# A change to a kernel

A Trainium2 kernel in raw Bass. Each change is traced through the code before it is run; then its result is given, and at the end why.

## The kernel

This version passes the check below. Parts that the changes do not touch are left out, as marked.

~~~python
from contextlib import ExitStack
import concourse.bass as bass
from concourse import mybir
P = 128
F32, F16, I32 = mybir.dt.float32, mybir.dt.float16, mybir.dt.int32
ALU = mybir.AluOpType
ACT = mybir.ActivationFunctionType
AX = mybir.AxisListType.X
EPS = 1e-5
WINDOW = 64
SLOTS = 13
BASES = 8
OH = 6
SLOT_ROWS = 256
U = 2
LOW = 64
XN_SCALE = 1024.0
EXPONENT = 0x7F800000
def build_gnn_moe(nc, x, src, dst, gcn_W, gcn_b, lin_W, lin_b, gate_W, gate_b, bn_gamma, bn_beta,
                  Wr, br, ln_g, ln_b, W1, b1, W2, b2, out):
    N, D = x.shape
    E, _, H = W1.shape
    EDGES = src.shape[0]
    NT = -(-N // P)
    NPAD = NT * P
    KD, KH = D // P, H // P
    LAST = N - (NT - 1) * P
    BODY = 2 * SLOTS
    ET = BODY * 2 * E
    ROWS = ET // 4
    FULL = EDGES // (4 * P)
    TAIL = EDGES - FULL * 4 * P
    XG = (NT - 1) // 4
    CH = 400
    NCH = NPAD // CH
    ST = (2 * N + E * (SLOT_ROWS - 1)) // SLOT_ROWS
    SC = ST * SLOT_ROWS // P
    NB = ST // U
    HIGH = NPAD // LOW
    DUMP = 2 * NPAD
    EW = E * KD * H
# ... lines 42 to 45 left out
    CB = CG + E * KD
    CV = CB + E * KD
    PROWS = CV + 5 * KD
    t_dram = nc.dram_tensor("message_table", (NPAD, 2 * D), F16, kind="Internal").ap()
    xnT_dram = nc.dram_tensor("xnT_table", (P, KD, NPAD), F32, kind="Internal").ap()
    dinv_dram = nc.dram_tensor("dinv_row", (NT, P), F32, kind="Internal").ap()
    xn_dram = nc.dram_tensor("token_table", (NPAD, 2 * D), F16, kind="Internal").ap()
    y_dram = nc.dram_tensor("expert_rows", (DUMP + SC * P, D), F32, kind="Internal").ap()
    with ExitStack() as ctx:
        def sb(name, shape, dt):
            return ctx.enter_context(nc.sbuf_tensor(name, shape, dt))
        def sem(name):
            return ctx.enter_context(nc.semaphore(name))
        WALL = sb("WALL", [P, 4 * EW], F16)
# ... lines 60 to 63 left out
        mask_lo = WALL[:, 0:LOW * ET].rearrange("p (k t) -> p k t", t=ET)
        mask_hi = WALL[:, LOW * ET:(LOW + HIGH) * ET].rearrange("p (k t) -> p k t", t=ET)
        brow = WALL[0:1, 3 * EW:3 * EW + 2 * H].bitcast(F32)
        A = sb("A", [P, KD * NPAD], F32)
        B = sb("B", [P, KD * NPAD], F32)
        R = sb("R", [P, SLOTS * D], F32)
        S = sb("S", [P, KD * H], F32)
        AT = A[:].rearrange("p (k n) -> p k n", k=KD)
        BT = B[:].rearrange("p (k n) -> p k n", k=KD)
        BR = B[:].rearrange("p (t d) -> p t d", d=D)
        RS = R[:].rearrange("p (s d) -> p s d", d=D)
# ... lines 75 to 87 left out
        lo16 = R[:, 3 * ET:3 * ET + ET // 2].bitcast(F16)
        hi16 = R[:, 3 * ET + ET // 2:4 * ET].bitcast(F16)
        XN = [RS[:, 7, :], RS[:, 8, :]]
        XS = [RS[:, 9, :], RS[:, 10, :]]
        TS = [RS[:, 11, :], RS[:, 12, :]]
        TH = [RS[:, 0, :].bitcast(F16), RS[:, 1, :].bitcast(F16)]
# ... lines 94 to 96 left out
        DX = S[:, KD * D:KD * D + KD * CH].rearrange("p (k n) -> p k n", k=KD)
# ... lines 98 to 101 left out
        iota = sb("iota", [P, P], F32)
# ... lines 103 to 115 left out
        wp2 = small[:, 6:7]
# ... lines 117 to 120 left out
        iota_p = small[:, 24:25]
        zsc, zinv = small[:, 27:28], small[:, 28:29]
# ... lines 123 to 127 left out
        svx = A[:, 22 * P:22 * P + 6 * NT].rearrange("p (t v) -> p t v", v=6)
# ... lines 129 to 132 left out
        HN = [RS[:, 0, :], RS[:, 1, :]]
        V = [RS[:, 2, :], RS[:, 3, :]]
        VT = [RS[:, 4, :], RS[:, 5, :]]
        XH = [RS[:, 6, :].bitcast(F16), RS[:, 7, :].bitcast(F16)]
        WrS = RS[:, 8, 0:KD * E].rearrange("p (k e) -> p k e", k=KD)
        brS = RS[:, 8, 16:16 + E]
        NE = NT * E
        def rt(i):
            return A[:, i * 256:i * 256 + NE].rearrange("p (t e) -> p t e", e=E)
        tri = A[:, 20 * 256:20 * 256 + P]
        valid = A[:, 21 * 256:21 * 256 + NT]
        far = A[:, 21 * 256 + 32:21 * 256 + 32 + NT]
        iota16 = A[:, 22 * 256:22 * 256 + P // 2].bitcast(F16)
        LO = [A[:, 22 * 256 + 64 + 64 * i:22 * 256 + 128 + 64 * i].bitcast(F16) for i in range(2)]
        V2 = [A[:, 23 * 256 + 64 * (1 + i):23 * 256 + 64 * (2 + i)].bitcast(F16)
              .rearrange("p (v t) -> p v t", v=2) for i in range(2)]
        wts = route[:, 0:2 * NT].rearrange("p (k t) -> p k t", k=2)
        gidx = route[:, 2 * NT:2 * NT + SC].bitcast(I32)
        sidx = route[:, 2 * NT + SC:2 * NT + 2 * SC].bitcast(I32)
        exp_i = route[:, 2 * NT + 2 * SC:2 * NT + 2 * SC + ST].bitcast(I32)
        g0 = 2 * NT + 2 * SC + ST
        gi = route[:, g0:g0 + 4].bitcast(I32)
        si = route[:, g0 + 4:g0 + 8].bitcast(I32)
        XT16 = [A[:, 512 * i:512 * (i + 1)].bitcast(F16).rearrange("p (v k t) -> p v k t", v=2, k=KD) for i in range(2)]
        HF = A[:, 1024:3072]
        HHI = A[:, 3072:4096].bitcast(F16)
        HLO = A[:, 4096:5120].bitcast(F16)
        XGr = [RS[:, i, :].bitcast(F16) for i in range(4)]
        Y = [RS[:, 4 + i, :] for i in range(4)]
        FIN = [A[:, 2048 * i:2048 * (i + 1)].rearrange("p (t k d) -> p t k d", t=4, k=2) for i in range(2)]
        def ps(name, shape, dt=F32):
            return ctx.enter_context(nc.psum_tensor(name, shape, dt))
        PH = ps("ph", [P, 2048])
        Q = [PH[:, 512 * i:512 * (i + 1)] for i in range(4)]
        G = [PH[:, 0:1024].rearrange("p (m n) -> p m n", m=KD), PH[:, 1024:2048].rearrange("p (m n) -> p m n", m=KD)]
        PA = [ps("pa0", [P, 512]), ps("pa1", [P, 512])]
        PB = ps("pb", [P, 512])
        P16 = ps("p16", [P, 1024], F16)
        MS = [PA[0], PA[1], Q[1], Q[2]]
        s_const0, s_const, s_pads = sem("const0"), sem("const"), sem("pads")
        s_edges, s_xlast, s_par, s_gcnw, s_linw = (sem(n) for n in ("edges", "xlast", "par", "gcnw", "linw"))
        s_x = [sem(f"xin{i}") for i in range(4)]
# ... lines 175 to 177 left out
        s_edges_done, s_masks, s_hist, s_degsq, s_dinv = (
            sem(n) for n in ("edges_done", "masks", "hist", "degsq", "dinv"))
        s_par_T, s_params, s_mean, s_sq = (sem(n) for n in ("par_T", "params", "mean", "sq"))
# ... lines 181 to 204 left out
        s_xh_st = [sem(f"xh_st{i}") for i in range(2)]
        s_tri, s_sh, s_exp, s_msum, s_cnt, s_onehots, s_perm, s_routed = (
            sem(n) for n in ("tri", "sh", "exp", "msum", "cnt", "onehots", "perm", "routed"))
        s_b2 = sem("b2")
        s_xg = [sem(f"xg{i}") for i in range(4)]
        s_sc = [sem(f"sc{i}") for i in range(4)]
        s_gcopy, s_xgT, s_xt, s_h1, s_gelu, s_hs, s_y, s_yr = (
            sem(n) for n in ("gcopy", "xgT", "xt", "h1", "gelu", "hs", "y", "yr"))
        s_yload = [sem(f"yload{i}") for i in range(2)]
        s_fin0, s_fin, s_out = sem("fin0"), sem("fin"), sem("out")
        block = ctx.enter_context(nc.Block())
        ds = bass.ds
        @block.sync
        def _(sp):
            sp.wait_ge(s_pads, 3)
# ... lines 220 to 223 left out
            for i in range(4):
                sp.dma_start(BR[:, i * XG:(i + 1) * XG, :],
                             x[i * XG * P:(i + 1) * XG * P, :].rearrange("(t p) d -> p t d", p=P)).then_inc(s_x[i], 16)
            sp.dma_start(BR[0:LAST, NT - 1, :], x[(NT - 1) * P:N, :]).then_inc(s_xlast, 16)
            sp.dma_start(gcnW, gcn_W.rearrange("(k p) n -> p k n", p=P)).then_inc(s_gcnw, 16)
            sp.dma_start(linWv, lin_W.rearrange("(k p) n -> p k n", p=P)).then_inc(s_linw, 16)
            def store_tile(t, i):
                sp.wait_ge(s_xTc, t + 1)
                sp.dma_start(xnT_dram[:, :, ds(t * P, P)], XS[i].rearrange("p (k n) -> p k n", k=KD)).then_inc(s_xs_st[i], 16)
                sp.wait_ge(s_tlo, t + 1)
                sp.dma_start(t_dram[ds(t * P, P), :], TH[i]).then_inc(s_t_st[i], 16)
# ... lines 235 to 256 left out
            for c in range(NCH // 2):
                sp.dma_start(R[:, 2 * c * CH:2 * (c + 1) * CH],
                             dinv_dram.rearrange("t p -> (t p)")[2 * c * CH:2 * (c + 1) * CH].rearrange("(a n) -> a n", a=1)
                             .to_broadcast([P, 2 * CH])).then_inc(s_dbc[c], 16)
            sp.wait_ge(s_h, NCH)
            sp.wait_ge(s_xpad2, 1)
            for i in range(4):
                sp.dma_start(BR[:, i * XG:(i + 1) * XG, :],
                             x[i * XG * P:(i + 1) * XG * P, :].rearrange("(t p) d -> p t d", p=P)).then_inc(s_xr[i], 16)
            sp.dma_start(BR[0:LAST, NT - 1, :], x[(NT - 1) * P:N, :]).then_inc(s_xr[4], 16)
            sp.dma_start(WrS, Wr.rearrange("(k p) e -> p k e", p=P)).then_inc(s_wr, 16)
            sp.dma_start(brS, br.rearrange("(a e) -> a e", a=1).to_broadcast([P, E])).then_inc(s_wr, 16)
            sp.dma_start(S[:], b2.rearrange("(a e) d -> a (e d)", a=1).to_broadcast([P, E * D])).then_inc(s_b2, 16)
            def store_token(t, i):
                sp.wait_ge(s_xlo, t + 1)
                sp.dma_start(xn_dram[ds(t * P, P), :], XH[i]).then_inc(s_xh_st[i], 16)
            with sp.Fori(0, NT // 2) as g:
                for i in range(2):
                    store_token(g * 2 + i, i)
            store_token(NT - 1, 0)
            for i in range(4):
                sp.wait_ge(s_sc[i], 16 * NB)
            def load_y(g, i):
                sp.dma_start(FIN[i], y_dram[ds(g * 8 * P, 8 * P), :].rearrange("(t p k) d -> p t k d", p=P, k=2)
                             ).then_inc(s_yload[i], 16)
            def store_out(g):
                sp.wait_ge(s_fin, g * 4 + 4)
                sp.dma_start(out[ds(g * 4 * P, 4 * P), :].rearrange("(t p) d -> p t d", p=P),
                             BR[:, ds(g * 4, 4), :]).then_inc(s_out, 16)
            load_y(0, 0)
            load_y(1, 1)
            for g in range(NT // 4 - 2):
                store_out(g)
                load_y(g + 2, g % 2)
            store_out(NT // 4 - 2)
            sp.dma_start(FIN[0][0:LAST, 0, :, :], y_dram[(NT - 1) * 2 * P:(NT - 1) * 2 * P + 2 * LAST, :]
                         .rearrange("(p k) d -> p k d", k=2)).then_inc(s_yload[0], 16)
            store_out(NT // 4 - 1)
            sp.wait_ge(s_fin, NT)
            sp.dma_start(out[(NT - 1) * P:N, :], BR[0:LAST, NT - 1, :]).then_inc(s_out, 16)
            sp.wait_ge(s_out, 16 * (NT // 4 + 1))
            for i in range(2):
                sp.wait_ge(s_t_st[i], 16)
        @block.gpsimd
        def _(pool):
            pool.memset(edge_d, N).then_inc(s_pads, 1)
            pool.memset(edge_s, N).then_inc(s_pads, 1)
            pool.memset(BR[:, NT - 1, :], 0.0).then_inc(s_pads, 1)
            pool.memset(ident[:], 0.0).then_inc(s_const0, 1)
            pool.memset(ones[:], 1.0).then_inc(s_const, 1)
# ... lines 307 to 313 left out
            pool.wait_ge(s_const0, 1)
            pool.affine_select(out=ident[:], in_=ident[:], compare_op=ALU.not_equal, fill=1.0, base=0,
                               pattern=[[-1, P]], channel_multiplier=1).then_inc(s_const, 1)
            pool.wait_ge(s_edges_done, 1)
            for half in range(2):
                a, b = half * ET // 2, (half + 1) * ET // 2
                for j in range(HIGH):
                    last = pool.tensor_scalar(mask_hi[:, j, a:b], hi16[:, a:b], float(j), None, ALU.is_equal)
                last.then_inc(s_hi_masks, 1)
            pool.wait_ge(s_t_st[0], 16 * (NT - NT // 2))
            pool.wait_ge(s_t_st[1], 16 * (NT // 2))
            pool.wait_ge(s_edges_done, 1)
            pool.wait_ge(s_tT, NT)
# ... lines 327 to 329 left out
            def gather_body(n0, c0, round0):
                for r in range(2):
                    pool.tensor_copy(idx_ring[:, r * SLOTS:(r + 1) * SLOTS],
                                     src_i[:, ds(c0 + r * SLOTS, SLOTS)]).then_inc(s_idx, 1)
                    pool.wait_ge(s_idx, round0 + (r + 1))
                    for j in range(SLOTS):
                        pool.wait_ge(s_msg, n0 + (r * SLOTS + j + 1))
                        pool.sem_inc(s_hold, 1)
                        pool.indirect_dma_start(
                            out=RS[:, j, :].bitcast(F16), out_offset=None, in_=t_dram[:, :],
                            in_offset=bass.IndirectOffsetOnAxis(ap=idx_ring[:, r * SLOTS + j:r * SLOTS + j + 1], axis=0),
                        ).then_inc(s_slot[j], 16)
# ... lines 342 to 349 left out
            def dx(c):
                pool.wait_ge(s_tanh, c + 1)
                pool.wait_ge(s_dxg, c + 1)
                pool.tensor_tensor(DX, AT[:, :, ds(c * CH, CH)], BT[:, :, ds(c * CH, CH)], ALU.subtract).then_inc(s_dx, 1)
# ... lines 354 to 356 left out
            pool.wait_ge(s_h, NCH)
            pool.memset(BR[:, NT - 1, :], 0.0).then_inc(s_xpad2, 1)
            pool.wait_ge(s_hn, NT)
            pool.affine_select(out=tri, in_=ones[:], compare_op=ALU.is_gt, fill=0.0, base=0,
# ... lines 361 to 368 left out
            pool.wait_ge(s_routed, 1)
            pool.wait_ge(s_xh_st[0], 16 * (NT - NT // 2))
            pool.wait_ge(s_xh_st[1], 16 * (NT // 2))
            def gather_x(n, i, count, first):
                if not first:
                    pool.wait_ge(s_xgT, n - 1)
                pool.tensor_copy(gi[:, 2 * i:2 * i + 2], gidx[:, ds(n * 2, 2)]).then_inc(s_gcopy, 1)
                pool.wait_ge(s_gcopy, count)
                pool.sem_inc(s_hold, 1)
                for h in range(2):
                    j = 2 * i + h
                    pool.indirect_dma_start(out=XGr[j], out_offset=None, in_=xn_dram[:, :],
                                            in_offset=bass.IndirectOffsetOnAxis(ap=gi[:, j:j + 1], axis=0)
                                            ).then_inc(s_xg[j], 16)
# ... lines 383 to 395 left out
            def turn(b, first, gathers):
                for i in range(U):
                    n = b * U + i
                    if i < gathers:
                        gather_x(n + 3, 1 - i, n * 2 + 4, False)
                        scatter_y(n, b, i, n * 2 + 5, first)
                    else:
                        scatter_y(n, b, i, n + ST + 1, first)
# ... lines 404 to 411 left out
        def _(act):
# ... lines 413 to 416 left out
            for v, n in rows:
                act.dma_start(prow[r0:r0 + n, :], v).then_inc(s_par, 16)
                r0 += n
            act.wait_ge(s_mean, 1)
            act.activation(nst[:, 3, :], nst[:, 2, :], ACT.Sqrt, bias=epst, scale=1.0 / D).then_inc(s_sq, 1)
            act.wait_ge(s_hist, 1)
# ... lines 423 to 429 left out
            def copy_xT(t, i, first):
                act.wait_ge(s_xT, t + 1)
                if not first:
                    act.wait_ge(s_xs_st[i], (t - i) * 8)
                    act.wait_ge(s_xw, t - 1)
                act.activation(XS[i], Q[i][:, 0:D], ACT.Copy).then_inc(s_xTc, 1)
            def messages(t, i, first):
                act.wait_ge(s_xw, t + 1)
                if not first:
                    act.wait_ge(s_tT, t - 1)
                    act.wait_ge(s_tlo, t - 1)
                act.activation(TS[i], PA[i][:, 0:D], ACT.Copy, scale=nst[:, 5, ds(t, 1)]).then_inc(s_ts, 1)
                if not first:
                    act.wait_ge(s_t_st[i], (t - i) * 8)
                act.wait_ge(s_ts, t + 1)
                act.activation(TH[i][:, 0:D], TS[i], ACT.Copy).then_inc(s_thi, 1)
# ... lines 446 to 475 left out
            def tanh(c):
                act.wait_ge(s_zs, c + 1)
                for m in range(KD):
                    last = act.activation(AT[:, m, ds(c * CH, CH)], AT[:, m, ds(c * CH, CH)], ACT.Tanh,
                                          bias=params[:, CV + m:CV + m + 1], scale=zinv)
                last.then_inc(s_tanh, 1)
# ... lines 482 to 493 left out
            def norm_tile(t, i, first):
                if not first:
                    act.wait_ge(s_hT, t - 1)
                for m in range(KD):
                    last = act.activation(HN[i][:, m * P:(m + 1) * P], AT[:, m, ds(t * P, P)], ACT.Identity,
                                          bias=bbi[:, m:m + 1], scale=bsc[:, m:m + 1])
                last.then_inc(s_hn, 1)
# ... lines 501 to 510 left out
            def token(t, i, first):
                act.wait_ge(s_vT, t + 1)
                if not first:
                    act.wait_ge(s_log, t - 1)
                act.activation(VT[i], PA[i][:, 0:D], ACT.Copy).then_inc(s_vTc, 1)
                if not first:
                    act.wait_ge(s_xh_st[i], (t - i) * 8)
                act.activation(XH[i][:, 0:D], V[i], ACT.Copy).then_inc(s_xhi, 1)
            for i in range(2):
# ... lines 520 to 547 left out
        def _(pe):
# ... lines 549 to 562 left out
            pe.transpose(PB[:, 0:PROWS], prow[0:PROWS, :], ident[0:PROWS, 0:PROWS]).then_inc(s_par_T, 1)
            pe.wait_ge(s_gmax, 1)
            pe.transpose(PA[0][0:1, 0:P], wam, ident[:]).then_inc(s_gmax_pe, 1)
            pe.wait_ge(s_gmax, 2)
            pe.matmul(PA[1][:, 0:1], ones[0:1, :], wamr[0:1, :], start=True, stop=True).then_inc(s_gmax_pe, 1)
            for half in range(2):
                pe.wait_ge(s_masks, (half + 1) * (LOW // 8))
                pe.wait_ge(s_hi_masks, half + 1)
                if half == 0:
                    pe.wait_ge(s_edges_done, 1)
                for t in range(half * ET // 2, (half + 1) * ET // 2):
                    mm = pe.matmul(Q[0][0:LOW, 0:HIGH], mask_lo[:, :, t], mask_hi[:, :, t],
                                   start=(t == 0), stop=(t == ET - 1))
            mm.then_inc(s_hist, 1)
            pe.wait_ge(s_gcnw, 16)
            def x_T(t, i, first):
                pe.wait_ge(s_xn, t + 1)
                if not first:
                    pe.wait_ge(s_xTc, t - 1)
                for k in range(KD):
                    last = pe.transpose(Q[i][:, k * P:(k + 1) * P], XN[i][:, k * P:(k + 1) * P], ident[:])
                last.then_inc(s_xT, 1)
            def times_gcn(t, i, first):
                pe.wait_ge(s_xTc, t + 1)
                if not first:
                    pe.wait_ge(s_ts, t - 1)
                for k in range(KD):
                    last = pe.matmul(PA[i][:, 0:D], XS[i][:, k * P:(k + 1) * P], gcnW[:, k, :],
                                     start=(k == 0), stop=(k == KD - 1))
                last.then_inc(s_xw, 1)
            def t_T(t, i, first):
                pe.wait_ge(s_ts, t + 1)
                if not first:
                    pe.wait_ge(s_z0, t - 1)
                for k in range(KD):
                    last = pe.transpose(Q[2 + i][:, k * P:(k + 1) * P], TS[i][:, k * P:(k + 1) * P], ident[:])
                last.then_inc(s_tT, 1)
# ... lines 600 to 622 left out
            def sums(n0, round0, step=None):
                for k in range(BODY):
# ... lines 625 to 628 left out
                    pe.wait_ge(s_oh, n0 + (k + 1))
                    pe.wait_ge(s_zadd, n0 + (k + (3 if k < BODY % 4 else 1)))
                    for m in range(KD):
                        for v in range(2):
# ... lines 633 to 640 left out
            def top(u):
                pe.wait_ge(s_w_am, u + 1)
                pe.transpose(PB[0:1, 128:256], wam, ident[:]).then_inc(s_w_amT, 1)
            def spread(u):
                pe.wait_ge(s_w_amr, u + 1)
                pe.matmul(PB[:, 256:257], ones[0:1, :], wamr[0:1, :], start=True, stop=True).then_inc(s_w_bc, 1)
# ... lines 647 to 676 left out
                def step(k):
                    if k == 9:
                        top(e + E)
                    if k == 12:
                        spread(e + E)
# ... lines 682 to 688 left out
            def gate(c, i, first):
                pe.wait_ge(s_tanh, c + 1)
                if not first:
                    pe.wait_ge(s_dxg, c)
                for m in range(KD):
                    for k in range(KD):
                        last = pe.matmul(G[i][:, m, 0:CH], gateW[:, k, m * P:(m + 1) * P],
                                         AT[:, k, ds(c * CH, CH)], start=(k == 0), stop=(k == KD - 1))
                last.then_inc(s_gate, 1)
# ... lines 698 to 702 left out
            def rows_of(t, i, first):
                pe.wait_ge(s_hn, t + 1)
                if not first:
                    pe.wait_ge(s_x2, t - 1)
                for k in range(KD):
                    last = pe.transpose(PA[i][:, k * P:(k + 1) * P], HN[i][:, k * P:(k + 1) * P], ident[:])
                last.then_inc(s_hT, 1)
# ... lines 710 to 716 left out
            def v_T(t, i, first):
                pe.wait_ge(s_v, t + 1)
                if not first:
                    pe.wait_ge(s_vTc, t - 1)
                for k in range(KD):
                    last = pe.transpose(PA[i][:, k * P:(k + 1) * P], V[i][:, k * P:(k + 1) * P], ident[:])
                last.then_inc(s_vT, 1)
            def router(t, i):
                pe.wait_ge(s_vTc, t + 1)
                for k in range(KD):
                    last = pe.matmul(PB[:, ds(t * E, E)], VT[i][:, k * P:(k + 1) * P], WrS[:, k, :],
                                     start=(k == 0), stop=(k == KD - 1))
                last.then_inc(s_log, 1)
# ... lines 730 to 739 left out
            router(NT - 2, 1)
            router(NT - 1, 0)
            pe.wait_ge(s_msum, 1)
            pe.wait_ge(s_tri, 4)
            pe.matmul(Q[0][:, 0:NE], tri, rt(6).rearrange("p t e -> p (t e)"), start=True, stop=True)
            pe.matmul(Q[1][:, 0:NE], ones[:], rt(6).rearrange("p t e -> p (t e)"), start=True, stop=True).then_inc(s_cnt, 1)
            def place(g, first, last):
                for i in range(2):
                    pe.wait_ge(s_onehots, g * 2 + i + 1)
                    mm = pe.matmul(Q[2][:, 0:2 * SC], LO[i], V2[i].rearrange("p v t -> p (v t)"),
                                   start=first and i == 0, stop=last and i == 1)
                    mm.then_inc(s_perm, 1)
            place(0, True, False)
            with pe.Fori(1, NT - 1) as g:
                place(g, False, False)
            place(NT - 1, False, True)
            pe.wait_ge(s_routed, 1)
            def tokens_T(n, b, i, first):
                for h in range(2):
                    pe.wait_ge(s_xg[2 * i + h], (b + 1) * 16)
                if not first:
                    pe.wait_ge(s_xt, n)
                for h in range(2):
                    for q in range(4):
                        last = pe.transpose(P16[:, q * SLOT_ROWS + h * P:q * SLOT_ROWS + (h + 1) * P],
                                            XGr[2 * i + h][:, q * P:(q + 1) * P], ident16[:])
                last.then_inc(s_xgT, 1)
# ... lines 767 to 780 left out
            def down(n, e, first):
                if not first:
                    pe.wait_ge(s_yr, n * 2)
                for half in range(2):
                    pe.wait_ge(s_hs, n * 4 + 2 * (half + 1))
                    for c in range(half * KH // 2, (half + 1) * KH // 2):
                        for hv, w in ((HHI, W2hi), (HHI, W2lo), (HLO, W2hi)):
# ... lines 788 to 793 left out
            def expert(n):
                return pe.value_load(exp_i[0:1, ds(n, 1)], min_val=0, max_val=E - 1)
            def turn(b, first, last):
                before = None if first else expert(b * U - 1)
                es = [expert(b * U + i) for i in range(U)]
                for i in range(U):
                    n = b * U + i
                    if not (last and i == U - 1):
                        tokens_T(n + 1, b if i < U - 1 else b + 1, 1 - i, False)
                    up(n, es[i], i, first and i == 0)
                    if i or not first:
                        down(n - 1, es[i - 1] if i else before, first)
# ... lines 806 to 812 left out
        def _(dve):
            made = [0]
            def link(ins):
                made[0] += 1
                ins.then_inc(s_dve, 1)
                dve.wait_ge(s_dve, made[0])
# ... lines 819 to 831 left out
            def tiles_of(v):
                return v.rearrange("p (q c) -> p q c", c=4)
            def rows4(q):
                return q[:, 0:ET].rearrange("p (c q) -> p q c", c=4)
# ... lines 836 to 855 left out
            dve.tensor_copy(ident16[:], ident[:])
            def combine(sv):
                m_e, q_e, m_o, q_o = (sv[:, :, v:v + 1].rearrange("p t a -> p (t a)") for v in (1, 2, 4, 5))
                dve.tensor_tensor(nst[:, 0, :], m_e, m_o, ALU.add)
                dve.tensor_tensor(nst[:, 2, :], q_e, q_o, ALU.add)
                link(dve.tensor_tensor(nst[:, 1, :], m_e, m_o, ALU.subtract))
                link(dve.tensor_tensor(nst[:, 1, :], nst[:, 1, :], nst[:, 1, :], ALU.mult))
                dve.tensor_scalar(nst[:, 0, :], nst[:, 0, :], 0.5, None, ALU.mult)
                return dve.scalar_tensor_tensor(out=nst[:, 2, :], in0=nst[:, 1, :], scalar=D / 4.0, in1=nst[:, 2, :],
                                                op0=ALU.mult, op1=ALU.add)
            for i in range(4):
                dve.wait_ge(s_x[i], 16)
                with dve.Fori(i * XG, (i + 1) * XG) as t:
                    dve.bn_stats(svx[:, ds(t, 1), :].rearrange("p a v -> p (a v)"),
                                 BR[:, ds(t, 1), :].rearrange("p a d -> p (a d)"))
            dve.wait_ge(s_xlast, 16)
            link(dve.bn_stats(svx[:, NT - 1, :], BR[:, NT - 1, :]))
            combine(svx).then_inc(s_mean, 1)
            for half in range(2):
                a, b = half * ET // 2, (half + 1) * ET // 2
                with dve.Fori(0, LOW // 8) as g:
                    for j in range(8):
                        last = dve.tensor_scalar(mask_lo[:, ds(g * 8 + j, 1), a:b].rearrange("p a t -> p (a t)"),
                                                 lo16[:, a:b], iota[:, ds(g * 8 + j, 1)], None, ALU.is_equal)
                    last.then_inc(s_masks, 1)
                if half == 0:
                    dve.wait_ge(s_gcnw, 16)
                    dve.tensor_reduce(wam, S[:, 0:KD * D], AX, ALU.max, apply_absolute_value=True).then_inc(s_gmax, 1)
                    dve.wait_ge(s_gmax_pe, 1)
                    dve.tensor_reduce(wamr[0:1, :], PA[0][0:1, 0:P], AX, ALU.max).then_inc(s_gmax, 1)
            dve.wait_ge(s_gmax_pe, 2)
            link(dve.tensor_scalar(wmax, PA[1][:, 0:1], 1e-30, None, ALU.max))
            link(dve.tensor_scalar(wp2.bitcast(I32), wmax.bitcast(I32), EXPONENT, None, ALU.bitwise_and))
            link(dve.reciprocal(zsc, wp2))
            dve.tensor_scalar(zinv, wp2, 2.0 ** 15 / (2 * D) and (2 * D) / 2.0 ** 15, None, ALU.mult)
            link(dve.tensor_scalar(zsc, zsc, 2.0 ** 15 / (2 * D), None, ALU.mult))
            dve.wait_ge(s_sq, 1)
            dve.reciprocal(nst[:, 6, :], nst[:, 3, :]).then_inc(s_sq, 1)
            dve.wait_ge(s_degsq, 1)
            link(dve.reciprocal(dinv[:], nst[:, 4, :]))
            dve.tensor_scalar(nst[:, 5, :], dinv[:], zsc, None, ALU.mult).then_inc(s_dinv, 1)
            dve.wait_ge(s_sq, 2)
            def xn_tile(t, i, first):
                if not first:
                    dve.wait_ge(s_xT, t - 1)
                dve.tensor_scalar(XN[i], BR[:, ds(t, 1), :].rearrange("p a d -> p (a d)"), nst[:, 0, ds(t, 1)],
                                  nst[:, 6, ds(t, 1)], ALU.subtract, ALU.mult).then_inc(s_xn, 1)
            def t_low(t, i, first):
                dve.wait_ge(s_thi, t + 1)
                dve.tensor_tensor(TH[i][:, D:2 * D], TS[i], TH[i][:, 0:D], ALU.subtract).then_inc(s_tlo, 1)
            def z0_tile(t, i):
                dve.wait_ge(s_tT, t + 1)
                dve.tensor_copy(AT[:, :, ds(t * P, P)],
                                Q[2 + i][:, 0:D].rearrange("p (k n) -> p k n", k=KD)).then_inc(s_z0, 1)
# ... lines 910 to 927 left out
            def onehot(n0, c0, k):
                dve.wait_ge(s_msg, n0 + (SLOTS - OH + 1 + k))
                dve.tensor_scalar(oh[:, k % OH, :], iota_w[:], dst_rel[:, ds(c0 + k, 1)], None, ALU.is_equal).then_inc(s_oh, 1)
            def add(n0, base, k):
                dve.wait_ge(s_msg, n0 + (SLOTS + k + 1))
                dve.wait_ge(s_zadd, n0 + (k + 4))
                z = AT[:, :, ds(base, WINDOW)]
                dve.tensor_tensor(z, z, MS[k % 4][:, 0:KD * WINDOW].rearrange("p (m w) -> p m w", m=KD),
                                  ALU.add).then_inc(s_zadd, 1)
# ... lines 937 to 951 left out
            def row_max(u):
                dve.wait_ge(s_w_amT, u + 1)
                dve.tensor_reduce(wamr[0:1, :], PB[0:1, 128:256], AX, ALU.max).then_inc(s_w_amr, 1)
            def scale(u):
                dve.wait_ge(s_w_bc, u + 1)
                dve.tensor_scalar(wmax, PB[:, 256:257], 1e-30, None, ALU.max).then_inc(s_w_sc0, 1)
                dve.wait_ge(s_w_sc0, u * 3 + 1)
                dve.tensor_scalar(wp2.bitcast(I32), wmax.bitcast(I32), EXPONENT, None, ALU.bitwise_and).then_inc(s_w_sc0, 1)
                dve.wait_ge(s_w_sc0, u * 3 + 2)
                dve.reciprocal(wmax, wp2).then_inc(s_w_sc0, 1)
                dve.wait_ge(s_w_sc0, u * 3 + 3)
            def low_part(u, dest, hi):
                dve.wait_ge(s_w_hi, u + 1)
                dve.scalar_tensor_tensor(out=dest, in0=S[:], scalar=wsc, in1=hi, op0=ALU.mult,
                                         op1=ALU.subtract).then_inc(s_w_lo, 1)
# ... lines 967 to 1016 left out
            with dve.If(npass > 1):
                with dve.Fori(1, npass) as w:
                    dve.wait_ge(s_zadd, w * ET + 4)
                    dve.tensor_scalar(iota_w[:], iota_w[:], float(WINDOW), None, ALU.add).then_inc(s_passb, 1)
                    dve.tensor_scalar(base_i[:, :, 0:BODY], base_i[:, :, 0:BODY], float(WINDOW), float(NPAD - WINDOW), ALU.add,
                                      ALU.min).then_inc(s_passb, 1)
# ... lines 1023 to 1035 left out
            def mix(c, i):
                h = AT[:, :, ds(c * CH, CH)]
                dve.wait_ge(s_sig, c + 1)
                dve.wait_ge(s_dx, c + 1)
                dve.tensor_tensor(h, DX, G[i][:, :, 0:CH],
                                  ALU.mult).then_inc(s_dxg, 1)
                dve.wait_ge(s_dxg, c + 2)
                dve.tensor_tensor(h, h, BT[:, :, ds(c * CH, CH)], ALU.add).then_inc(s_mix, 1)
                dve.wait_ge(s_mix, c + 1)
                dve.tensor_scalar(h, h, 0.0, None, ALU.max).then_inc(s_h, 1)
                dve.wait_ge(s_h, c + 1)
            def node_stats(c, n):
                for m in range(KD):
                    last = dve.bn_stats(bsv[:, m, ds(c, 1), :].rearrange("p a v -> p (a v)"), AT[:, m, ds(c * CH, n)])
                return last
# ... lines 1051 to 1066 left out
            def x2_tile(t, i):
                v = BR[:, ds(t, 1), :].rearrange("p a d -> p (a d)")
                dve.wait_ge(s_hT, t + 1)
                dve.tensor_tensor(v, v, PA[i][:, 0:D], ALU.add).then_inc(s_x2, 1)
                dve.wait_ge(s_x2, t + 1)
                return dve.bn_stats(svh[:, ds(t, 1), :].rearrange("p a v -> p (a v)"), v)
# ... lines 1073 to 1078 left out
            link(x2_tile(NT - 1, 0))
            combine(svh).then_inc(s_var, 1)
            dve.wait_ge(s_sq1, 1)
            link(dve.reciprocal(nst[:, 6, :], nst[:, 3, :]))
# ... lines 1083 to 1088 left out
            def token(t, i, first):
                if not first:
                    dve.wait_ge(s_vT, t - 1)
                    dve.wait_ge(s_xlo, t - 1)
                dve.tensor_scalar(V[i], BR[:, ds(t, 1), :].rearrange("p a d -> p (a d)"), nst[:, 0, ds(t, 1)],
                                  nst[:, 7, ds(t, 1)], ALU.subtract, ALU.mult).then_inc(s_v, 1)
            def token_low(t, i):
                dve.wait_ge(s_xhi, t + 1)
                dve.tensor_tensor(XH[i][:, D:2 * D], V[i], XH[i][:, 0:D], ALU.subtract).then_inc(s_xlo, 1)
# ... lines 1098 to 1108 left out
            def bc_e(v):
                return v.rearrange("p (t a) -> p t a", a=1).to_broadcast([P, NT, E])
            def bc_t(v, n=E):
                return v.rearrange("p (a e) -> p a e", a=1).to_broadcast([P, NT, n])
# ... lines 1113 to 1115 left out
            TOT, INC, SL, TMP = rt(7), rt(8), rt(9), rt(10)
# ... lines 1117 to 1128 left out
            def choose(one, best, index):
                link(dve.tensor_reduce(best, PR, AX, ALU.max))
                link(dve.tensor_tensor(EQ, PR, bc_e(best), ALU.is_equal))
                link(dve.scalar_tensor_tensor(out=EQ, in0=EQ, scalar=-float(E), in1=bc_t(iota[:, E:2 * E]),
                                              op0=ALU.mult, op1=ALU.add))
                link(dve.tensor_reduce(index, EQ, AX, ALU.min))
                link(dve.tensor_tensor(one, bc_t(iota[:, 0:E]), bc_e(index), ALU.is_equal))
# ... lines 1136 to 1174 left out
                link(dve.tensor_copy(posi.rearrange("p (t k) -> p t k", k=2)[:, :, k:k + 1],
                                     pos.rearrange("p (t a) -> p t a", a=1)))
            link(dve.tensor_scalar(pi2, posi, P - 1, None, ALU.bitwise_and))
            link(dve.tensor_copy(lane, pi2))
            link(dve.tensor_scalar(pi2, posi, P.bit_length() - 1, None, ALU.arith_shift_right))
            link(dve.tensor_copy(tile_of, pi2))
            def onehots(g, first):
                for i in range(2):
                    n = g * 2 + i
                    if not first:
                        dve.wait_ge(s_perm, n - 1)
                    dve.tensor_scalar(LO[i], iota16, lane[:, ds(n, 1)], None, ALU.is_equal)
                    dve.tensor_scalar(V2[i][:, 0, :], iota16[:, 0:SC], tile_of[:, ds(n, 1)], iota[:, ds(n + 1, 1)],
                                      ALU.is_equal, ALU.mult)
                    dve.tensor_scalar(V2[i][:, 1, :], iota16[:, 0:SC], tile_of[:, ds(n, 1)], iota_p,
                                      ALU.is_equal, ALU.mult).then_inc(s_onehots, 1)
            onehots(0, True)
            with dve.Fori(1, NT) as g:
                onehots(g, False)
            ef = rt(15).rearrange("p t e -> p (t e)")[:, 0:ST]
            link(dve.tensor_scalar(ef, iota[:, 0:ST], tend[:, 0:1], None, ALU.is_ge))
            for e in range(1, E):
                link(dve.scalar_tensor_tensor(out=ef, in0=iota[:, 0:ST], scalar=tend[:, e:e + 1], in1=ef,
                                              op0=ALU.is_ge, op1=ALU.add))
            dve.tensor_scalar(exp_i, ef, float(E - 1), None, ALU.min)
            dve.wait_ge(s_perm, 2 * NT)
            v1, lane_s = Q[2][:, 0:SC], Q[2][:, SC:2 * SC]
            sf = [rt(16 + a).rearrange("p t e -> p (t e)")[:, 0:SC] for a in range(4)]
            slot_id = A[:, 21 * 256 + 64:21 * 256 + 64 + SC]
            filled, vi, vh, tok = sf
            link(dve.tensor_scalar(filled, v1, 0.0, None, ALU.is_gt))
            link(dve.tensor_scalar(vi.bitcast(I32), v1, -1.0, 0.0, ALU.add, ALU.max))
# ... lines 1207 to 1219 left out
            def expert(n):
                return dve.value_load(exp_i[0:1, ds(n, 1)], min_val=0, max_val=E - 1)
            def result(n, e, b, i, first):
                for h in range(2):
                    j = 2 * i + h
                    if h == 0:
                        dve.wait_ge(s_y, n * 2 + 2)
                    if not first:
                        dve.wait_ge(s_sc[j], b * 16)
                    dve.scalar_tensor_tensor(out=Y[j], in0=PA[h][:, 0:D], scalar=sc2[:, ds(e, 1)],
                                             in1=b2bc[:, ds(e, 1), :].rearrange("p a d -> p (a d)"),
                                             op0=ALU.mult, op1=ALU.add).then_inc(s_yr, 1)
            def split(n, e, half, first):
                c0, c1 = half * KH // 2 * SLOT_ROWS, (half + 1) * KH // 2 * SLOT_ROWS
                dve.wait_ge(s_gelu, n * KH + (half + 1) * KH // 2)
                if not first:
                    dve.wait_ge(s_y, n * 2 + (half - 1))
                dve.tensor_scalar(HHI[:, c0:c1], HF[:, c0:c1], shs[:, ds(e, 1)], None, ALU.mult).then_inc(s_hs, 1)
                dve.wait_ge(s_hs, n * 4 + (2 * half + 1))
                dve.scalar_tensor_tensor(out=HLO[:, c0:c1], in0=HF[:, c0:c1], scalar=shs[:, ds(e, 1)],
                                         in1=HHI[:, c0:c1], op0=ALU.mult, op1=ALU.subtract).then_inc(s_hs, 1)
            def step(n, e, before, b, i, first_tile, first_turn):
                split(n, e, 0, first_tile)
                if not first_tile:
                    result(n - 1, before, b, 1 - i, first_turn)
                split(n, e, 1, first_tile)
# ... lines 1246 to 1254 left out
            result(ST - 1, expert(ST - 1), NB - 1, 1, False)
            def final(t, y, rows):
                o = BR[0:rows, ds(t, 1), :].rearrange("p a d -> p (a d)")
                dve.scalar_tensor_tensor(out=o, in0=y[0:rows, 0, :], scalar=wts[0:rows, 0, ds(t, 1)], in1=o,
                                         op0=ALU.mult, op1=ALU.add).then_inc(s_fin0, 1)
                dve.wait_ge(s_fin0, t + 1)
                dve.scalar_tensor_tensor(out=o, in0=y[0:rows, 1, :], scalar=wts[0:rows, 1, ds(t, 1)], in1=o,
                                         op0=ALU.mult, op1=ALU.add).then_inc(s_fin, 1)
            with dve.Fori(0, NT // 8) as g:
                for i in range(2):
                    dve.wait_ge(s_yload[i], (g + 1) * 16)
                    for a in range(4):
                        final(g * 8 + i * 4 + a, FIN[i][:, a], P)
            dve.wait_ge(s_yload[0], (NT // 8 + 1) * 16)
            final(NT - 1, FIN[0][:, 0], LAST)
_INS = ['x', 'src', 'dst', 'L0_gnn_gcn_W', 'L0_gnn_gcn_b', 'L0_gnn_lin_W', 'L0_gnn_lin_b', 'L0_gnn_gate_W',
        'L0_gnn_gate_b', 'L0_gnn_bn_gamma', 'L0_gnn_bn_beta', 'L0_ffn_Wr', 'L0_ffn_br', 'L0_ffn_ln_g', 'L0_ffn_ln_b',
        'L0_ffn_W1', 'L0_ffn_b1', 'L0_ffn_W2', 'L0_ffn_b2']
def kernel(**inputs):
    import numpy as _np
    import concourse.bacc as _bacc
# ... lines 1276 to 1279 left out
    for name in _INS:
        a = _np.ascontiguousarray(inputs[name])
        arrays[f"in_{name}"] = a
        args.append(nc.dram_tensor(f"in_{name}", a.shape, _mybir.dt.from_np(a.dtype), kind="ExternalInput").ap())
    args.append(nc.dram_tensor("out_0", inputs["x"].shape, _mybir.dt.float32, kind="ExternalOutput").ap())
# ... lines 1285 to 1288 left out
~~~

## The check

Each version is built for the chip and then run in the instruction-level simulator with its race detector on. The run must end, and the outputs must be finite and agree with the reference within bounds. A version can fail by a data race, a semaphore race, a deadlock, NaN or inf, wrong values, a read of memory that it has not written, or a refusal by the build. The simulator fills memory that was never written with NaN and refuses most reads of bytes that still belong to an earlier tile. The race detector takes semaphore waits and drains, with what follows from them, as order. Queue order serves between TensorE's matmuls and transposes, except in the row-tile case below; on another engine it does not order a compute instruction's write after an earlier compute instruction's read, whatever the distance. It also counts as data races, when nothing orders them, two engines on one PSUM bank and 32-partition quadrant, reads included; two matmuls from different row tiles of one tiling mode into one bank and quadrant; and two Pool instructions in which different Q7 cores both read or both write the same 16 partitions, the cores being counted from each operand's start partition. A wait on an engine's compute instruction covers its earlier compute instructions. Most reads of SBUF or PSUM bytes last written under another tensor's name are refused, padding included.

## Change 1, to the kernel above

~~~diff
--- before.py
+++ after.py
@@ -10,6 +10,7 @@
 WINDOW = 64
 SLOTS = 13
 BASES = 8
+PART = 10
 OH = 6
 SLOT_ROWS = 256
 U = 2
@@ -143,9 +144,9 @@
         valid = A[:, 21 * 256:21 * 256 + NT]
         far = A[:, 21 * 256 + 32:21 * 256 + 32 + NT]
         iota16 = A[:, 22 * 256:22 * 256 + P // 2].bitcast(F16)
-        LO = [A[:, 22 * 256 + 64 + 64 * i:22 * 256 + 128 + 64 * i].bitcast(F16) for i in range(2)]
-        V2 = [A[:, 23 * 256 + 64 * (1 + i):23 * 256 + 64 * (2 + i)].bitcast(F16)
-              .rearrange("p (v t) -> p v t", v=2) for i in range(2)]
+        LO = R[:, 0:NT * P].bitcast(F16).rearrange("p (t n) -> p t n", n=P)
+        V2 = A[:, 0:2 * NT * SC].bitcast(F16).rearrange("p (v t n) -> p v t n", v=2, n=SC)
+        lt16 = A[:, 22 * 256 + 64:22 * 256 + 64 + 2 * NT].bitcast(F16).rearrange("p (v t) -> p v t", v=2)
         wts = route[:, 0:2 * NT].rearrange("p (k t) -> p k t", k=2)
         gidx = route[:, 2 * NT:2 * NT + SC].bitcast(I32)
         sidx = route[:, 2 * NT + SC:2 * NT + 2 * SC].bitcast(I32)
@@ -159,7 +160,7 @@
         HLO = A[:, 4096:5120].bitcast(F16)
         XGr = [RS[:, i, :].bitcast(F16) for i in range(4)]
         Y = [RS[:, 4 + i, :] for i in range(4)]
-        FIN = [A[:, 2048 * i:2048 * (i + 1)].rearrange("p (t k d) -> p t k d", t=4, k=2) for i in range(2)]
+        FIN = [A[:, 2048 * i:2048 * (i + 1)].rearrange("p (t k d) -> p t k d", t=4, k=2) for i in range(3)]
         def ps(name, shape, dt=F32):
             return ctx.enter_context(nc.psum_tensor(name, shape, dt))
         PH = ps("ph", [P, 2048])
@@ -210,7 +211,7 @@
         s_sc = [sem(f"sc{i}") for i in range(4)]
         s_gcopy, s_xgT, s_xt, s_h1, s_gelu, s_hs, s_y, s_yr = (
             sem(n) for n in ("gcopy", "xgT", "xt", "h1", "gelu", "hs", "y", "yr"))
-        s_yload = [sem(f"yload{i}") for i in range(2)]
+        s_yload = [sem(f"yload{i}") for i in range(3)]
         s_fin0, s_fin, s_out = sem("fin0"), sem("fin"), sem("out")
         block = ctx.enter_context(nc.Block())
         ds = bass.ds
@@ -283,15 +284,15 @@
                 sp.wait_ge(s_fin, g * 4 + 4)
                 sp.dma_start(out[ds(g * 4 * P, 4 * P), :].rearrange("(t p) d -> p t d", p=P),
                              BR[:, ds(g * 4, 4), :]).then_inc(s_out, 16)
-            load_y(0, 0)
-            load_y(1, 1)
-            for g in range(NT // 4 - 2):
+            for g in range(3):
+                load_y(g, g)
+            for g in range(NT // 4):
                 store_out(g)
-                load_y(g + 2, g % 2)
-            store_out(NT // 4 - 2)
-            sp.dma_start(FIN[0][0:LAST, 0, :, :], y_dram[(NT - 1) * 2 * P:(NT - 1) * 2 * P + 2 * LAST, :]
-                         .rearrange("(p k) d -> p k d", k=2)).then_inc(s_yload[0], 16)
-            store_out(NT // 4 - 1)
+                if g + 3 < NT // 4:
+                    load_y(g + 3, g % 3)
+                elif g + 3 == NT // 4:
+                    sp.dma_start(FIN[g % 3][0:LAST, 0, :, :], y_dram[(NT - 1) * 2 * P:(NT - 1) * 2 * P + 2 * LAST, :]
+                                 .rearrange("(p k) d -> p k d", k=2)).then_inc(s_yload[g % 3], 16)
             sp.wait_ge(s_fin, NT)
             sp.dma_start(out[(NT - 1) * P:N, :], BR[0:LAST, NT - 1, :]).then_inc(s_out, 16)
             sp.wait_ge(s_out, 16 * (NT // 4 + 1))
@@ -317,7 +318,7 @@
             pool.wait_ge(s_edges_done, 1)
             for half in range(2):
                 a, b = half * ET // 2, (half + 1) * ET // 2
-                for j in range(HIGH):
+                for j in range(HIGH // 2):
                     last = pool.tensor_scalar(mask_hi[:, j, a:b], hi16[:, a:b], float(j), None, ALU.is_equal)
                 last.then_inc(s_hi_masks, 1)
             pool.wait_ge(s_t_st[0], 16 * (NT - NT // 2))
@@ -566,7 +567,7 @@
             pe.wait_ge(s_gmax, 2)
             pe.matmul(PA[1][:, 0:1], ones[0:1, :], wamr[0:1, :], start=True, stop=True).then_inc(s_gmax_pe, 1)
             for half in range(2):
-                pe.wait_ge(s_masks, (half + 1) * (LOW // 8))
+                pe.wait_ge(s_masks, half + 1)
                 pe.wait_ge(s_hi_masks, half + 1)
                 if half == 0:
                     pe.wait_ge(s_edges_done, 1)
@@ -743,16 +744,12 @@
             pe.wait_ge(s_tri, 4)
             pe.matmul(Q[0][:, 0:NE], tri, rt(6).rearrange("p t e -> p (t e)"), start=True, stop=True)
             pe.matmul(Q[1][:, 0:NE], ones[:], rt(6).rearrange("p t e -> p (t e)"), start=True, stop=True).then_inc(s_cnt, 1)
-            def place(g, first, last):
-                for i in range(2):
-                    pe.wait_ge(s_onehots, g * 2 + i + 1)
-                    mm = pe.matmul(Q[2][:, 0:2 * SC], LO[i], V2[i].rearrange("p v t -> p (v t)"),
-                                   start=first and i == 0, stop=last and i == 1)
-                    mm.then_inc(s_perm, 1)
-            place(0, True, False)
-            with pe.Fori(1, NT - 1) as g:
-                place(g, False, False)
-            place(NT - 1, False, True)
+            for n in range(2 * NT):
+                if n % PART == 0:
+                    pe.wait_ge(s_onehots, n // PART + 1)
+                mm = pe.matmul(Q[2][:, 0:2 * SC].rearrange("p (v t) -> p v t", v=2), LO[:, n, :], V2[:, :, n, :],
+                               start=(n == 0), stop=(n == 2 * NT - 1))
+            mm.then_inc(s_perm, 1)
             pe.wait_ge(s_routed, 1)
             def tokens_T(n, b, i, first):
                 for h in range(2):
@@ -863,31 +860,29 @@
                 dve.tensor_scalar(nst[:, 0, :], nst[:, 0, :], 0.5, None, ALU.mult)
                 return dve.scalar_tensor_tensor(out=nst[:, 2, :], in0=nst[:, 1, :], scalar=D / 4.0, in1=nst[:, 2, :],
                                                 op0=ALU.mult, op1=ALU.add)
-            for i in range(4):
-                dve.wait_ge(s_x[i], 16)
-                with dve.Fori(i * XG, (i + 1) * XG) as t:
-                    dve.bn_stats(svx[:, ds(t, 1), :].rearrange("p a v -> p (a v)"),
-                                 BR[:, ds(t, 1), :].rearrange("p a d -> p (a d)"))
-            dve.wait_ge(s_xlast, 16)
-            link(dve.bn_stats(svx[:, NT - 1, :], BR[:, NT - 1, :]))
-            combine(svx).then_inc(s_mean, 1)
             for half in range(2):
                 a, b = half * ET // 2, (half + 1) * ET // 2
-                with dve.Fori(0, LOW // 8) as g:
-                    for j in range(8):
-                        last = dve.tensor_scalar(mask_lo[:, ds(g * 8 + j, 1), a:b].rearrange("p a t -> p (a t)"),
-                                                 lo16[:, a:b], iota[:, ds(g * 8 + j, 1)], None, ALU.is_equal)
-                    last.then_inc(s_masks, 1)
+                for j in range(LOW):
+                    dve.tensor_scalar(mask_lo[:, j, a:b], lo16[:, a:b], float(j), None, ALU.is_equal)
+                for j in range(HIGH // 2, HIGH):
+                    last = dve.tensor_scalar(mask_hi[:, j, a:b], hi16[:, a:b], float(j), None, ALU.is_equal)
+                last.then_inc(s_masks, 1)
                 if half == 0:
                     dve.wait_ge(s_gcnw, 16)
                     dve.tensor_reduce(wam, S[:, 0:KD * D], AX, ALU.max, apply_absolute_value=True).then_inc(s_gmax, 1)
                     dve.wait_ge(s_gmax_pe, 1)
                     dve.tensor_reduce(wamr[0:1, :], PA[0][0:1, 0:P], AX, ALU.max).then_inc(s_gmax, 1)
+            for t in range(NT):
+                if t % XG == 0:
+                    dve.wait_ge(s_x[t // XG] if t < 4 * XG else s_xlast, 16)
+                last = dve.bn_stats(svx[:, t, :], BR[:, t, :])
+            link(last)
+            combine(svx).then_inc(s_mean, 1)
             dve.wait_ge(s_gmax_pe, 2)
             link(dve.tensor_scalar(wmax, PA[1][:, 0:1], 1e-30, None, ALU.max))
             link(dve.tensor_scalar(wp2.bitcast(I32), wmax.bitcast(I32), EXPONENT, None, ALU.bitwise_and))
             link(dve.reciprocal(zsc, wp2))
-            dve.tensor_scalar(zinv, wp2, 2.0 ** 15 / (2 * D) and (2 * D) / 2.0 ** 15, None, ALU.mult)
+            dve.tensor_scalar(zinv, wp2, (2 * D) / 2.0 ** 15, None, ALU.mult)
             link(dve.tensor_scalar(zsc, zsc, 2.0 ** 15 / (2 * D), None, ALU.mult))
             dve.wait_ge(s_sq, 1)
             dve.reciprocal(nst[:, 6, :], nst[:, 3, :]).then_inc(s_sq, 1)
@@ -1178,26 +1173,27 @@
             link(dve.tensor_copy(lane, pi2))
             link(dve.tensor_scalar(pi2, posi, P.bit_length() - 1, None, ALU.arith_shift_right))
             link(dve.tensor_copy(tile_of, pi2))
-            def onehots(g, first):
-                for i in range(2):
-                    n = g * 2 + i
-                    if not first:
-                        dve.wait_ge(s_perm, n - 1)
-                    dve.tensor_scalar(LO[i], iota16, lane[:, ds(n, 1)], None, ALU.is_equal)
-                    dve.tensor_scalar(V2[i][:, 0, :], iota16[:, 0:SC], tile_of[:, ds(n, 1)], iota[:, ds(n + 1, 1)],
-                                      ALU.is_equal, ALU.mult)
-                    dve.tensor_scalar(V2[i][:, 1, :], iota16[:, 0:SC], tile_of[:, ds(n, 1)], iota_p,
-                                      ALU.is_equal, ALU.mult).then_inc(s_onehots, 1)
-            onehots(0, True)
-            with dve.Fori(1, NT) as g:
-                onehots(g, False)
+            link(dve.tensor_copy(lt16[:, 0, :], lane))
+            link(dve.tensor_copy(lt16[:, 1, :], tile_of))
+            def spread_to(v, n):
+                return v.rearrange("p (t a) -> p t a", a=1).to_broadcast([P, PART, n])
+            for c in range(2 * NT // PART):
+                r = slice(c * PART, (c + 1) * PART)
+                dve.tensor_tensor(LO[:, r, :], spread_to(lt16[:, 0, r], P),
+                                  iota16.rearrange("p (a n) -> p a n", a=1).to_broadcast([P, PART, P]), ALU.is_equal)
+                link(dve.tensor_tensor(V2[:, 1, r, :], spread_to(lt16[:, 1, r], SC),
+                                       iota16[:, 0:SC].rearrange("p (a n) -> p a n", a=1).to_broadcast([P, PART, SC]),
+                                       ALU.is_equal))
+                link(dve.tensor_tensor(V2[:, 0, r, :], V2[:, 1, r, :], spread_to(iota16[:, c * PART + 1:(c + 1) * PART + 1], SC),
+                                       ALU.mult))
+                dve.tensor_scalar(V2[:, 1, r, :], V2[:, 1, r, :], iota_p, None, ALU.mult).then_inc(s_onehots, 1)
             ef = rt(15).rearrange("p t e -> p (t e)")[:, 0:ST]
             link(dve.tensor_scalar(ef, iota[:, 0:ST], tend[:, 0:1], None, ALU.is_ge))
             for e in range(1, E):
                 link(dve.scalar_tensor_tensor(out=ef, in0=iota[:, 0:ST], scalar=tend[:, e:e + 1], in1=ef,
                                               op0=ALU.is_ge, op1=ALU.add))
             dve.tensor_scalar(exp_i, ef, float(E - 1), None, ALU.min)
-            dve.wait_ge(s_perm, 2 * NT)
+            dve.wait_ge(s_perm, 1)
             v1, lane_s = Q[2][:, 0:SC], Q[2][:, SC:2 * SC]
             sf = [rt(16 + a).rearrange("p t e -> p (t e)")[:, 0:SC] for a in range(4)]
             slot_id = A[:, 21 * 256 + 64:21 * 256 + 64 + SC]
@@ -1260,13 +1256,12 @@
                 dve.wait_ge(s_fin0, t + 1)
                 dve.scalar_tensor_tensor(out=o, in0=y[0:rows, 1, :], scalar=wts[0:rows, 1, ds(t, 1)], in1=o,
                                          op0=ALU.mult, op1=ALU.add).then_inc(s_fin, 1)
-            with dve.Fori(0, NT // 8) as g:
-                for i in range(2):
-                    dve.wait_ge(s_yload[i], (g + 1) * 16)
-                    for a in range(4):
-                        final(g * 8 + i * 4 + a, FIN[i][:, a], P)
-            dve.wait_ge(s_yload[0], (NT // 8 + 1) * 16)
-            final(NT - 1, FIN[0][:, 0], LAST)
+            for g in range(NT // 4):
+                dve.wait_ge(s_yload[g % 3], (g // 3 + 1) * 16)
+                for a in range(4):
+                    final(g * 4 + a, FIN[g % 3][:, a], P)
+            dve.wait_ge(s_yload[NT // 4 % 3], (NT // 12 + 1) * 16)
+            final(NT - 1, FIN[NT // 4 % 3][:, 0], LAST)
 _INS = ['x', 'src', 'dst', 'L0_gnn_gcn_W', 'L0_gnn_gcn_b', 'L0_gnn_lin_W', 'L0_gnn_lin_b', 'L0_gnn_gate_W',
         'L0_gnn_gate_b', 'L0_gnn_bn_gamma', 'L0_gnn_bn_beta', 'L0_ffn_Wr', 'L0_ffn_br', 'L0_ffn_ln_g', 'L0_ffn_ln_b',
         'L0_ffn_W1', 'L0_ffn_b1', 'L0_ffn_W2', 'L0_ffn_b2']
~~~

### Trace

1. Hunks in order.
 - `PART = 10` is new.
 - `LO` moves from A to `R[:, 0:NT * P]`; `V2` moves to `A[:, 0:2 * NT * SC]`; `lt16` is new at A 22*256+64.
 - `FIN` and `s_yload` go from two to three; the sync tail loop is rewritten.
 - Pool builds half of `mask_hi`; PE waits `s_masks` at `half + 1`.
 - PE placement becomes 2*NT unrolled matmuls into Q[2], with one `s_perm` increment.
 - DVE builds all masks first, including the upper half of `mask_hi`; `bn_stats` follows, unrolled.
 - The `zinv` constant is simplified.
 - DVE one-hots are made in chunks of 10 with one `s_onehots` each; the wait on `s_perm` becomes 1.
 - The final loop uses three buffers.

2. Sizes. `b2` broadcast into `S[:]` needs E*D = KD*H. NPAD must divide into 128 and 400, and three tail groups plus chunks of 10 over 2*NT fit NT = 25, NPAD = 3200, XG = 6, HIGH = 50. D = 256 fits the 256-column row tiles (KD = 2). With E = 8, ST = 32 and SC = 64; the input shapes themselves are not printed, but these values agree with `rt(i)` ending at 25*256 = 6400 = KD*NPAD. R has 13*256 = 3328 columns, so LO (3200) fits: 6400 halves = 50 x 128. V2: 3200 words = 6400 halves = 2 x 50 x 64. lt16: 50 words = 2 x 50 halves, starting just behind iota16's 64 words. No overlap among the three.

3. Tail loop. Loads 0, 1, 2 go to FIN 0, 1, 2. Trip g=0 waits `s_fin` 4 and loads group 3 into FIN[0]; g=1 loads 4; g=2 loads 5; g=3 has 3+3 = 6 = NT//4, so the tail goes to FIN[0]. g=4 and 5 only store. DVE waits yload[0] at 16 (g=0), 32 (g=3), then 6%3 = 0 and 25//12+1 = 3 gives 48. Three loads on that semaphore: it matches. Each reuse follows `s_fin` of the group that read it. `s_out` ends at 7*16 = 16*(6+1). FIN[2] is A 4096:6144, inside A, and the sync queue first waits every `s_sc`, so the HLO reads are past. Closed.

4. Masks. Pool writes rows 0 to 24 of `mask_hi`, DVE 25 to 49; rows are disjoint and both engines only read hi16. DVE increments `s_masks` once per half, after row 49; its earlier mask_lo writes are covered by the same wait. PE waits 1, then 2, plus `s_hi_masks` 1, then 2. Counts agree.

5. Can the reordered DVE start deadlock? The `s_gmax` exchange needs PE to pass the prow transpose, which needs the parameter loads; ACT issues those before `act.wait_ge(s_mean, 1)`. PE's `s_hist` does not need `s_mean`. DVE's wait on `s_degsq` comes after its `s_mean` increment. No cycle in the printed lines.

6. Do the first DVE masks have an ordered lo16 and hi16? Formerly `link(dve.bn_stats(...))` stood between the producer and the mask reads; now `dve.tensor_copy(ident16[:], ident[:])` is the only printed neighbour. The Trainium skill, VectorE page, says the pipeline drain does not make a same-engine read after write safe without a semaphore. The producers are among left-out lines 836 to 855, so whether they end in a link cannot be decided. Left open.

7. bn_stats: t = 0, 6, 12, 18 wait s_x[0..3]; t = 24 waits s_xlast. The final `link(last)` covers all 25. Closed.

8. Chunk loop on DVE, c = 0: LO tiles 0 to 9 compare lt16 with iota16; V2[:, 1] gets the match, linked; V2[:, 0] multiplies it by iota16[1:11], linked; V2[:, 1] is scaled in place by iota_p, after the linked reader. c = 2 uses iota16[21:31]; c = 4 uses 41:51. Values up to 127 are exact in fp16. The results are n+1 and p, as before. PE at n = 0, 10, ..., 40 waits 1 to 5; five increments are made. LO[:, n, :] is 128 columns, V2[:, :, n, :] is 2 x 64, and Q[2] takes 128 fp32 columns in one bank. `start` is only at n = 0, `stop` at 49; `s_perm` reaches 1. Closed.

9. V2 covers rt(0) to rt(11) and the first 128 columns of rt(12). `lane` and `tile_of` are copied to lt16 with links first; `ef` is rt(15), `sf` rt(16..19). Where `tend` lies is left out, so its survival is not decided.

10. Who else uses R 0:3200 when LO is written? HN is RS 0 and 1, V RS 2 and 3, VT RS 4 and 5, XH RS 6 and 7, WrS and brS RS 8. V, VT and HN are read by PE and ACT; the logits need every router matmul, and `token_low` waits `s_xhi`. XH has a further reader: `sp.dma_start(xn_dram[ds(t * P, P), :], XH[i]).then_inc(s_xh_st[i], 16)`.

11. Is the last XH store complete before LO is written? XH[0] is R 1536:1792, XH[1] is R 1792:2048. Chunk c writes R 640c to 640c+639, so c = 2 (1280 to 1919) covers all of XH[0] and half of XH[1]; c = 3 (1920 to 2559) covers the rest.
 Stores: i = 0 has 13 (t = 0, 2, ..., 24), i = 1 has 12 (t = 1, ..., 23). The printed waits are these. ACT `act.wait_ge(s_xh_st[i], (t - i) * 8)` at t = 24 is 192, i.e. 12 stores; at t = 23 it is 176, i.e. 11 stores. Neither reaches the last store, 208 and 192. Pool waits `16 * (NT - NT // 2)` = 208 and 192, but only after `pool.wait_ge(s_routed, 1)`, and DVE's routing result follows the one-hots. Sync, after `store_token(NT - 1, 0)`, waits `s_sc`, much later.

12. Could another path order it? The store is issued after DVE's own `s_xlo`; that orders the DMA's start after token_low, not its read before LO. PE's placement waits only on `s_onehots`, DVE's own product. `s_log`, `s_cnt`, `s_msum` and `s_exp` come from compute engines, whose printed waits hold only the counts above. The Trainium skill, DMA page, says the full completion increment is the order an author has for a DMA. In the old kernel LO lay in A and the first rewrites of RS 6 and 7 were the expert results, reached through Pool's wait; DVE therefore had no need of an own wait. A left-out DVE wait on `s_xh_st` is not excluded, but no printed line shows one and the diff adds none.

13. Ranking. The unordered write of LO over XH while the last two token stores may still read it (t = 23 and 24) does not depend on the schedule for the race detector, since no printed wait joins them. The possible lo16 race and the place of `tend` rest on left-out lines. Counts, shapes and the tail rotation hold. The forecast is a data race in R between the xn_dram store and the DVE one-hot write.

Verdict before the run: it fails with a data race (chance of passing: 10 in 100).

### Result

The version failed with a data race.

~~~text
RaceCondition: Single-core race (core 0)
WRITE(R) without proper synchronization with prior op READ(R) that updates xh_st0 to 208, but this WRITE only waited on xh_st0 >= 192. The prior op is SDMA packets on HWDGE queue of SP (qSPDynamicHW) engines 0,1,2,3,4,5,6,7,8,9,10,11,12,13,14,15 (#116 on engine 0).
Prior Instruction I-190 :  SP DMACopy wait:S[xlo]>=25 out=[dt.float16@token_table_set+1572864:[[512, 128], [1, 512]]] in=[dt.float16@R_set+3072:[[6656, 128], [1, 512]]] queue=qSPDynamicHW mode=Copy oob_is_err=True cce_op=AluOpType.bypass single_packet=False ant_dge_precooked=True  update:S[xh_st0]+=16
Current Instruction I-8566 : DVE TensorTensor out=[dt.float16@R_set+2560:[[6656, 128], [1, 1280]]] in=[dt.float16@A_set+11412:[[12800, 128], [1, 10], [0, 128]], dt.float16@A_set+11264:[[12800, 128], [0, 10], [1, 128]]] op=AluOpType.is_equal 
~~~

## Trying a fix

Step 11 found this fault. Prior `I-190` is the t = 24 `store_token` read of XH[0], half 3072 of R, raising `xh_st0` to 208; current `I-8566` is the c = 2 `LO` write from half 2560, covered only to 192. DVE must wait for both stores' full counts, 208 and 192.

~~~diff
--- before.py
+++ after.py
@@ -1178,4 +1178,6 @@
             def spread_to(v, n):
                 return v.rearrange("p (t a) -> p t a", a=1).to_broadcast([P, PART, n])
+            dve.wait_ge(s_xh_st[0], 16 * (NT - NT // 2))
+            dve.wait_ge(s_xh_st[1], 16 * (NT // 2))
             for c in range(2 * NT // PART):
                 r = slice(c * PART, (c + 1) * PART)
~~~

Both waits stand before the first `LO` write, so every token store has finished reading XH[0] and XH[1]. The 13 and 12 stores supply 208 and 192, and they depend only on `s_xlo` and earlier work, so no cycle arises. `I-8566` is the third chunk, so the mask section and two chunks ran before the message. What remains is a reader of the tables that `V2` overwrites, above all `tend`, whose place is left out, and the three-buffer tail. Chance of passing: 85 in 100.

The patched version passed the check.

The pass confirms that waits for 208 and 192 suffice in the check; the patched version was not run on a chip. The patch cures the fault and keeps the whole change. It gives up a possible overlap: chunks 0 and 1 write only R halves 0 to 2559, below `XH`, yet wait too. No run tested the `s_xh_st[1]` wait alone. The forecast's doubts about `tend` and the tail did not come true.

## Why change 1 failed

The deciding rule is on the Trainium skill's DMA page: only the full completion increment shows that a DMA is done. `s_xlo` orders the start of a token store, not the end of its read. Before the change `LO` lay in A, and RS 6 and 7 were next rewritten as `Y`, behind Pool's full waits and gathers. The order is missing on a chip too, but the routing work in between may outlast the store; harm there was not shown.

The trace in hindsight. Steps 10 to 12 decided it and hold. The result settles the doubt in step 12 for the t = 24 store: no left-out DVE wait supplied the missing order. Steps 6 (producers of lo16 and hi16) and 9 (place of `tend`) rested on left-out lines. The patched version leaves both arrangements as the change made them and passes, so in the check neither is a fault. The t = 23 store, with 176 waited for against 192 needed, is not in the message; the patched version guards it as well. The input sizes in step 2 were inferred; the message bears out the 6400 columns of A and the 3328 of R. No printed line shows an `rt(i)` that ends at 25*256, as step 2 has it: each takes NE = 200 columns, and the highest one printed is rt(19).

To carry over. When a buffer that a compute engine writes moves onto memory that a DMA store reads, check that the new write is ordered after the last store's full count, for example by a wait on its own engine or through another engine that has waited for it. Here the wait in ACT's double-buffered `token` stops one store short of that count on each semaphore.
